# A change to a kernel

A Trainium2 kernel in raw Bass. Each change is traced through the code before it is run; then its result is given, and at the end why.

## The inputs

From the reference program:

~~~python
kernel_name = 'mk_prb_d1_jaxref_r8_7d6433'
~~~

The reference program's inputs, by name, type and shape:

~~~text
L0_attn_x: float32 [8, 512, 128]
L0_attn_W_Q: float32 [128, 128]
L0_attn_W_K: float32 [128, 128]
L0_attn_W_V: float32 [128, 128]
L0_attn_W_O: float32 [128, 128]
L0_ffn_Wg: float32 [8, 128]
L0_ffn_W1: float32 [8, 352, 128]
L0_ffn_W2: float32 [8, 128, 352]
L0_ffn_W3: float32 [8, 352, 128]
~~~

## The kernel

This version passes the check below. Parts that the changes do not touch are left out, as marked.

~~~python
from contextlib import ExitStack
import concourse.bass as bass
from concourse import mybir
F32 = mybir.dt.float32
BF16 = mybir.dt.bfloat16
I32 = mybir.dt.int32
ALU = mybir.AluOpType
ACT = mybir.ActivationFunctionType
AX = mybir.AxisListType
P = 128
B, L, D = 8, 512, 128
H, HD = 16, 8
NT = L // P
TILES = B * NT
E, HID, TOPK = 8, 352, 2
EPS = 1e-5
G = 4
GROUPS = H // G
STEPS = GROUPS * NT
PAIRS = H // 2
TERMS = 6
ROWS = 2 * TERMS * HD
MROWS = 2 * 3
RUNS = [(0, 3, 0), (3, 2, 1), (5, 1, 2)]
CHUNKS = -(-HID // P)
LAST = HID - (CHUNKS - 1) * P
XT = (TOPK * TILES * P + E * (P - 1)) // P
UNROLL = 8
BLANKS = 6
SLOT_TILES = XT + -XT % (4 * BLANKS)
ROW = D + 1
POOL_COMBINES = (2, 5)
DVE_COMBINES = [c for c in range(B) if c not in POOL_COMBINES]
USES = [
    (0, "A", "xnT", 2), (1, "A", "maxT", 1), (2, "A", "ctxT", -1), (2, "B", "v0", 2), (3, "A", "ctxnT", -1),
    (4, "A", "out", -1), (4, "B", "v1", 2), (5, "A", "maxT", 2), (6, "A", "ctxT", 0), (9, "A", "maxT", 3),
    (10, "A", "ctxT", 1), (10, "B", "q", 2), (11, "A", "qrot", 2), (11, "B", "k", 2), (12, "A", "krot", 2),
    (13, "A", "maxT", 4), (14, "A", "ctxT", 2),
]
PER_BATCH = len(USES)
LOOPED = B - 4
LATE = 2
ROUTE = B - LATE - 2
USES.append((14, "B", "count", 0))
ROUTED_AT = STEPS + 2
SEND_STEPS = [(b, s) for b in range(ROUTE + 1, B) for s in range(STEPS)
              if (b, s) > (ROUTE + 1, 2) and not (b == ROUTE + 1 and s >= 12)]
PER_STEP = 3
EXPERTS_AT = 10
def active(b, use):
    _, _, kind, rel = use
    if kind in ("maxT", "ctxT"):
        return 0 <= GROUPS * b + rel < GROUPS * B
    if kind == "count":
        return b == ROUTE
    return 0 <= b + rel < B
FIRST_BANK = {"xnT": 7, "v0": 0, "v1": 1, "q": 2, "qrot": 3, "k": 4, "krot": 5}
SHARES = [(0, NT), (NT, 2 * NT), (2 * NT, TILES)]
IDENTITY = 3
CONSTANTS = IDENTITY + 16
def place_of(h):
    return h % 2 * PAIRS + h // 2
ORDER = {}
for _b in range(-2, B + 1):
    for _u in USES:
        if active(_b, _u):
            ORDER[(_b, _u[2], _u[3])] = len(ORDER)
def at(base, slope, d):
    return base + slope * d if not isinstance(d, int) else base + slope * d
def block_kernel(nc, x, w_q, w_k, w_v, w_o, w_g, w1, w2, w3, cos_t, sin_t, own_head, out):
    with ExitStack() as ctx:
        def sb(name, shape, dt=F32):
            return ctx.enter_context(nc.sbuf_tensor(name, shape, dt))
        def sem(name):
            return ctx.enter_context(nc.semaphore(name))
        ps = ctx.enter_context(nc.psum_tensor("ps", [P, 8, 512], F32))
        ps_s = ps[:, 0:2, :]
        ps_m = ps[:, 2:6, :]
        ps_ctx = ps[:, 6, :]
        ps_misc = ps[:, 7, :]
        x_sb = sb("x_sb", [P, TILES, D])
        rows = sb("rows", [P, TILES, ROW])
        logits = sb("logits", [P, E, TILES])
        wqT, wkT = sb("wqT", [P, D]), sb("wkT", [P, D])
        wqr, wkr = sb("wqr", [P, D]), sb("wkr", [P, D])
        wvg = sb("wvg", [P, D + E])
        woT = sb("woT", [P, D])
        cos_sb, sin_sb = sb("cos_sb", [P, L]), sb("sin_sb", [P, L])
        ident = sb("ident", [P, P])
        ident_bf = sb("ident_bf", [P, P], BF16)
# ... lines 91 to 135 left out
        before = sb("before", [P, P], BF16)
# ... lines 137 to 143 left out
        hidT = [flat[:, 2 * HID + CHUNKS * P * i:2 * HID + CHUNKS * P * (i + 1)].rearrange("p (c n) -> p c n", n=P)
                for i in range(2)]
        y_sb = [v_stage[:, i, :] for i in range(4)]
        y_to = [sb(f"y_to{i}", [P, 1], I32) for i in range(UNROLL)]
        as_tiles = "p k (t d) -> p (k t) d"
        y_first = k_st[0][:].bitcast(F32).rearrange(as_tiles, d=D)
        y_second = [q_st[0][:].bitcast(F32).rearrange(as_tiles, d=D)[:, i:i + 2 * NT] for i in (0, 2 * NT)] + [
            a[:].rearrange(as_tiles, d=D) for a in (rope_a, rope_b)]
        slots = nc.dram_tensor("slots", (SLOT_TILES * P, ROW), F32).ap()
        results = nc.dram_tensor("results", ((2 * TILES + BLANKS) * P, D), F32).ap()
        terms = nc.dram_tensor("terms", (2, 2, TERMS, HD * H, L), BF16).ap()
# ... lines 155 to 159 left out
        pv_done, ctx_copied = sem("pv_done"), sem("ctx_copied")
        max_scores, max_found = sem("max_scores"), sem("max_found")
        max_split, max_rows = sem("max_split"), sem("max_rows")
        misc_filled, misc_emptied = sem("misc_filled"), sem("misc_emptied")
# ... lines 164 to 174 left out
        xt_loaded = [sem(f"xt_loaded{i}") for i in range(4)]
        y_sent = [sem(f"y_sent{i}") for i in range(4)]
        xT_made, xT_copied = sem("xT_made"), sem("xT_copied")
        gate_done, up_done = sem("gate_done"), sem("up_done")
        gate_made, hid_made = sem("gate_made"), sem("hid_made")
        hT_made, hidT_copied, y_made, y_copied = sem("hT_made"), sem("hidT_copied"), sem("y_made"), sem("y_copied")
        y_loaded = [sem(f"y_loaded{i}") for i in range(B // 2)]
        weights_known, combined, pool_combined, pool_sums = (
# ... lines 183 to 186 left out
        out_dram = out.rearrange("b (t p) d -> b p t d", p=P)
        def wait(eng, semaphore, value):
            if not isinstance(value, int):
                value = eng.to_reg(value)
                eng.wait_ge(x_first, 16)
            eng.wait_ge(semaphore, value)
        def use_no(b, kind, rel, d):
            return at(ORDER[(b, kind, rel)], PER_BATCH, d)
        def bank(b, kind):
            return ps[:, FIRST_BANK[kind] if b < 0 and kind in FIRST_BANK else 7, :]
        def uses(b, s, slot):
            if b == -1:
                when = [(7, "A") if u[2] in FIRST_BANK else u[:2] for u in USES]
            else:
                when = [u[:2] for u in USES]
            return [u for u, w in zip(USES, when) if w == (s, slot) and active(b, u)]
        def pipeline(eng, step, experts):
            for b in (-2, -1):
                for s in range(STEPS):
                    step(b, s, 0)
            for s in range(5):
                step(0, s, 0)
            with eng.Fori(0, LOOPED // 2) as it:
                for u in (0, 1):
                    for s in range(5, STEPS):
                        step(u, s, it * 2)
                    for s in range(5):
                        step(u + 1, s, it * 2)
            for b in range(LOOPED, B):
                for s in range(5 if b == LOOPED else 0, STEPS):
                    step(b, s, 0)
                    if (b, s) == (B - 1, EXPERTS_AT):
                        experts()
            for s in range(5):
                step(B, s, 0)
        def expert_loop(eng, tile):
            for j in range(UNROLL):
                tile(j, 0)
            with eng.Fori(1, XT // UNROLL) as it:
                for j in range(UNROLL):
                    tile(j, it * UNROLL)
            for j in range(XT // UNROLL * UNROLL, XT):
                tile(j, 0)
        def result(c, k):
            t = NT * c
            return y_first[:, t:t + NT] if k == 0 else y_second[c // 2][:, t % (2 * NT):t % (2 * NT) + NT]
        def peeled(j, d, n):
            return isinstance(d, int) and j < n
        @block.sync
        def _(sp):
# ... lines 237 to 244 left out
            def write_parts(b, d):
                if b >= 1:
                    wait(sp, stacks_loaded, at(4 * 16 * b, 64, d))
                for qk in (0, 1):
                    wait(sp, (q_split, k_split)[qk], at(b + 1, 1, d))
                    for t, n, part in RUNS:
                        src = parts[:, 0, 0:n, :] if qk == 0 else parts[:, 1, part:part + 1, :].to_broadcast([P, n, L])
                        sp.dma_start(terms[b % 2, qk, t:t + n].rearrange("t r l -> r t l"), src).then_inc(
                            (q_written, k_written)[qk], 16)
            def load_stacks(b, d):
                if b >= 2:
                    wait(sp, scores_made, at(4 * STEPS * (b - 1), 4 * STEPS, d))
                for qk in (0, 1):
                    wait(sp, (q_written, k_written)[qk], at(len(RUNS) * 16 * (b + 1), len(RUNS) * 16, d))
                    for hh in (0, 1):
                        rows_ = slice(hh * TERMS * HD, (hh + 1) * TERMS * HD)
                        dst = q_st[b % 2][rows_] if qk == 0 else k_st[b % 2][rows_, hh * PAIRS:(hh + 1) * PAIRS]
                        sp.dma_start(dst.rearrange("r p l -> r (p l)"), terms[b % 2, qk].rearrange(
                            "t (two d p) l -> two t d (p l)", two=2, d=HD)[hh]).then_inc(stacks_loaded, 16)
            def step(b, s, d):
                if s == 0 and -1 <= b < B - 1 and b != 0:
                    write_parts(b + 1, d)
                if s == 2 and -1 <= b < B - 1 and b != 0:
                    if b == -1:
                        sp.wait_ge(zeros_made, 2)
                    load_stacks(b + 1, d)
                if (b, s) == (-1, 4):
                    write_parts(1, 0)
                    load_stacks(1, 0)
                if s == 7 and 0 <= b < B:
                    load_expert(b, d)
                if s == 6 and 0 <= b < 4:
                    wait(sp, consts, CONSTANTS)
                    quarter = SLOT_TILES // 4
                    for i in range(0, quarter, BLANKS):
                        first = at((quarter * b + i) * P, quarter * P, d)
                        sp.dma_start(slots[bass.ds(first, BLANKS * P)].rearrange("(t p) n -> p t n", p=P),
                                     blank[:]).then_inc(slots_blank, 16)
                for u in USES:
                    if u[0] == s and u[2] == "maxT" and active(b, u):
                        grp, n = GROUPS * b + u[3], use_no(b, "maxT", u[3], d)
                        wait(sp, misc_emptied, n + 1)
                        pb = (b + u[3] // GROUPS) % 2
                        for pr in range(G // 2):
                            sp.dma_start(q_st[pb][ROWS:ROWS + MROWS, 2 * (u[3] % GROUPS) + pr, :],
                                         mrow[MROWS * pr:MROWS * (pr + 1), :]).then_inc(max_rows, 16)
                if (b, s) == (B - 1, EXPERTS_AT + 1):
                    load_results()
            def load_expert(e, d):
                ex = bass.ds(at(e, 1, d), 1)
                sp.dma_start(w1_sb[:, ex, :], w1[:, ex, :]).then_inc(ffn_w_loaded, 16)
                sp.dma_start(w3_sb[:, ex, :], w3[:, ex, :]).then_inc(ffn_w_loaded, 16)
                for c in range(CHUNKS):
                    n = P if c < CHUNKS - 1 else LAST
                    sp.dma_start(w2_sb[0:n, ex, c, :], w2[c * P:c * P + n, ex, :]).then_inc(ffn_w_loaded, 16)
            def load_results():
                for i in range(4):
                    sp.wait_ge(y_sent[i], 16 * len(range(i, XT, 4)))
                sp.wait_ge(scores_made, 4 * STEPS * (B - 1))
                n = 2 * NT
                for i in range(B // 2):
                    for k, dst in ((0, y_first[:, n * i:n * (i + 1)]), (1, y_second[i])):
                        src = results[(k * TILES + n * i) * P:(k * TILES + n * (i + 1)) * P]
                        sp.dma_start(dst, src.rearrange("(t p) d -> p t d", p=P)).then_inc(y_loaded[i], 16)
                for c in range(B - 1):
                    if c in POOL_COMBINES:
                        sp.wait_ge(pool_combined, POOL_COMBINES.index(c) + 1)
                    else:
                        sp.wait_ge(combined, DVE_COMBINES.index(c) + 1)
                    sp.dma_start(out_dram[c], x_sb[:, NT * c:NT * (c + 1), :]).then_inc(stored, 16)
            def experts():
                wait(sp, second_sent, 16 * TILES)
                def tile(j, d):
                    if not peeled(j, d, 4):
                        wait(sp, xT_copied, d + (j - 3))
                    sp.dma_start(xt[j % 4][:], slots[bass.ds((d + j) * P, P), :]).then_inc(
                        xt_loaded[j % 4], 16)
                expert_loop(sp, tile)
            pipeline(sp, step, experts)
            wait(sp, misc_emptied, len(ORDER))
            c = B - 1
            sp.dma_start(out_dram[c], x_sb[:, NT * c:NT * (c + 1), :]).then_inc(stored, 16)
            sp.wait_ge(stored, 16 * B)
        @block.tensor
        def _(pe):
            pe.wait_ge(w_loaded, 7 * 16)
            pe.wait_ge(consts, IDENTITY)
            def shared(b, u, d):
                kind, rel = u[2], u[3]
                n = use_no(b, kind, rel, d)
                misc = bank(b, kind)
                if kind == "qrot" and b == -2:
                    pe.wait_ge(rot_made, 1)
                if b < 0 and kind in FIRST_BANK and kind != "xnT":
                    pe.wait_ge(misc_emptied, ORDER[(b, "xnT", 2)] + 1)
                elif ORDER[(b, kind, rel)] > 0:
                    pe.wait_ge(misc_emptied, n)
                if kind == "maxT":
                    pe.wait_ge(max_split, at(GROUPS * b + rel + 1, GROUPS, d))
                    dst = misc.bitcast(BF16)
                    for qb in range(NT):
                        last = nc.tensor.transpose(dst[0:3 * G, qb * P:(qb + 1) * P],
                                                   msplit[:, qb].rearrange("p g t -> p (g t)"), ident_bf[:])
                elif kind == "ctxT":
                    pe.wait_ge(ctx_copied, at(GROUPS * b + rel + 1, GROUPS, d))
                    for qb in range(NT):
# ... lines 351 to 379 left out
            def late_rows():
                pe.wait_ge(late_made, 1)
                for t in range(LATE * NT):
                    last = nc.tensor.transpose(ps_s[:, t // NT, t % NT * P:(t % NT + 1) * P],
                                               rows[:, NT * (B - LATE) + t, 0:D], ident[:])
                last.then_inc(late_turned, 1)
            def late_router():
                pe.wait_ge(late_copied, 1)
                for t in range(LATE * NT):
                    last = nc.tensor.matmul(ps_s[:, 0, t * E:(t + 1) * E],
                                            probs[:, t // NT, t % NT * P:(t % NT + 1) * P], wvg[:, D:D + E],
                                            start=True, stop=True)
                last.then_inc(late_logits, 1)
            def step(b, s, d):
# ... lines 394 to 411 left out
                def score(j):
                    n = 4 * (STEPS * b + s) + j
                    if not live:
                        return
                    if n >= 2:
                        pe.wait_ge(probs_made, at(n - 1, 4 * STEPS, d))
                    h = G * g + j
                    nc.tensor.matmul(ps_s[:, j % 2, :], k_st[par][0:ROWS + MROWS, place_of(h), kb * P:(kb + 1) * P],
                                     q_st[par][0:ROWS + MROWS, h // 2, :],
                                     start=True, stop=True).then_inc(scores_made, 1)
                def maxima(half):
                    if not find:
                        return
                    h = G * mg + kb
                    m = 2 * (NT * grp + kb) + half
                    if m >= 2:
                        pe.wait_ge(max_found, at(m - 1, 2 * STEPS, d))
                    for qb in (2 * half, 2 * half + 1):
                        last = nc.tensor.matmul(ps_m[:, qb, :], q_st[mb][0:ROWS, h // 2, qb * P:(qb + 1) * P],
                                                k_st[mb][0:ROWS, place_of(h), :], start=True, stop=True)
                    last.then_inc(max_scores, 1)
                score(0)
                maxima(0)
                score(1)
                for u in uses(b, s, "A"):
                    shared(b, u, d)
                score(2)
                maxima(1)
                score(3)
                n = STEPS * b + s - 1
                if 0 <= n < STEPS * B:
                    pb, ps_ = (b if s else b - 1) % 2, (s - 1) % STEPS
                    pg, pk = ps_ // NT, ps_ % NT
                    pe.wait_ge(probs_made, at(4 * (n + 1), 4 * STEPS, d))
                    if pk == 0 and n >= NT:
                        pe.wait_ge(ctx_copied, at(n // NT, GROUPS, d))
                    if pk == 0 and pg == 0:
                        pe.wait_ge(v_placed, at(n // STEPS + 1, 1, d))
                    for j in range(G):
                        last = nc.tensor.matmul(ps_ctx[32 * j:32 * j + 32, :], v_st[pb][:, pk, G * pg + j, :],
                                                probs[:, 4 * (ps_ % 2) + j, :], start=(pk == 0), stop=(pk == NT - 1))
                    last.then_inc(pv_done, 1)
                for u in uses(b, s, "B"):
                    shared(b, u, d)
            def experts():
                pe.wait_ge(ffn_w_loaded, (2 + CHUNKS) * E * 16)
                pe.wait_ge(experts_known, 1)
                pe.wait_ge(misc_emptied, 1 + max(ORDER[(B - 1,) + u[2:]] for u in USES
                                                 if active(B - 1, u) and u[0] <= EXPERTS_AT))
                pe.wait_ge(probs_made, 4 * (STEPS * (B - 1) + EXPERTS_AT + 1))
                pe.wait_ge(max_found, 2 * STEPS * B)
                expert = [pe.alloc_register(f"expert{i}") for i in range(4)]
                def load_expert(j, d):
                    pe.reg_load(expert[j % 4], ex_i[0:1, bass.ds(d + j, 1)])
                def expert_of(j):
                    return pe.snap(expert[j % 4], min_val=0, max_val=E - 1)
                def turn(j, d):
                    pe.wait_ge(xt_loaded[j % 4], at(16 * (j // 4 + 1), 4, d))
                    if not peeled(j, d, 1):
                        pe.wait_ge(xT_copied, d + j)
                    nc.tensor.transpose(ps[:, 7, 0:P], xt[j % 4][:, 0:D], ident[:]).then_inc(xT_made, 1)
                def up(j, e, k):
                    nc.tensor.matmul(ps[:, 2 * (j % 2) + k, 0:HID], xT[j % 4],
                                     (w1_sb, w3_sb)[k][:, bass.ds(e, 1), :].rearrange("p a n -> p (a n)"),
                                     start=True, stop=True).then_inc((gate_done, up_done)[k], 1)
                def turn_hidden(j, d):
                    pe.wait_ge(hid_made, d + (j + 1))
                    if not peeled(j, d, 1):
                        pe.wait_ge(hidT_copied, d + j)
                    for c in range(CHUNKS):
                        m = P if c < CHUNKS - 1 else LAST
                        last = nc.tensor.transpose(ps[0:m, 4, c * P:(c + 1) * P], hid[j % 2][:, c * P:c * P + m],
                                                   ident[:])
                    last.then_inc(hT_made, 1)
                def down(j, d):
                    e = expert_of(j)
                    pe.wait_ge(hidT_copied, d + (j + 1))
                    if not peeled(j, d, 1):
                        pe.wait_ge(y_copied, d + j)
                    for c in range(CHUNKS):
                        m = P if c < CHUNKS - 1 else LAST
                        last = nc.tensor.matmul(ps[:, 5, 0:D], hidT[j % 2][0:m, c, :],
                                                w2_sb[0:m, bass.ds(e, 1), c, :].rearrange("p a n -> p (a n)"),
                                                start=(c == 0), stop=(c == CHUNKS - 1))
                    last.then_inc(y_made, 1)
                def tile(j, d):
                    e = expert_of(j)
                    pe.wait_ge(xT_copied, d + (j + 1))
                    if not peeled(j, d, 2):
                        pe.wait_ge(hid_made, d + (j - 1))
                    up(j, e, 0)
                    up(j, e, 1)
                    if not (isinstance(d, int) and j == XT - 1):
                        load_expert(j + 1, d)
                    if not peeled(j, d, 2):
                        down(j - 2, d)
                    if not (isinstance(d, int) and j >= XT - 2):
                        turn(j + 2, d)
                    if not peeled(j, d, 1):
                        turn_hidden(j - 1, d)
                load_expert(0, 0)
                turn(0, 0)
                turn(1, 0)
                expert_loop(pe, tile)
                down(XT - 2, 0)
                turn_hidden(XT - 1, 0)
                down(XT - 1, 0)
                pe.wait_ge(y_copied, XT)
            pipeline(pe, step, experts)
        @block.scalar
        def _(act):
            def shared(b, u, d):
# ... lines 524 to 537 left out
                else:
# ... lines 539 to 543 left out
                    if b + rel < B - LATE:
                        last = nc.scalar.copy(logits[:, :, bass.ds(at(NT * (b + rel) + t0, NT, d), 2)],
                                              both[:, :, D:D + E].rearrange("p t e -> p e t"))
                    last.then_inc(misc_emptied, 1)
            def step(b, s, d):
# ... lines 549 to 551 left out
                def exps(j0, j1):
                    for j in range(j0, j1):
                        n = 4 * (STEPS * b + s) + j
                        if j % 4 == 0 and n >= 8:
                            act.wait_ge(pv_done, at(n // 4 - 1, STEPS, d))
                        act.wait_ge(scores_made, at(n + 1, 4 * STEPS, d))
                        nc.scalar.activation(probs[:, n % 8, :], ps_s[:, j % 2, :], ACT.Exp,
                                             scale=float(HD) ** -0.5).then_inc(probs_made, 1)
                if live:
                    exps(0, 1)
                for u in uses(b, s - 1, "B"):
                    shared(b, u, d)
                n = STEPS * b + s - 1
                if n >= NT and n % NT == 0 and n // NT <= GROUPS * B:
                    copy_context(n // NT - 1, b, d)
# ... lines 567 to 582 left out
            def deviations(no):
                t0, t1 = SHARES[no]
                act.wait_ge(var_made, no + 1)
                nc.scalar.activation(root[:, t0:t1], var[:, t0:t1], ACT.Sqrt).then_inc(root_made, 1)
            def copy_context(grp, b, d):
                act.wait_ge(pv_done, at(NT * (grp + 1), STEPS, d))
                if grp >= 1:
                    act.wait_ge(misc_filled, ctx_use(grp - 1, b, d) + 1)
                nc.scalar.copy(ctx_sb[:], ps_ctx[:]).then_inc(ctx_copied, 1)
            def ctx_use(grp, b, d):
                for (bb, kind, rel), n in ORDER.items():
                    if kind == "ctxT" and GROUPS * bb + rel == grp:
                        return at(n, PER_BATCH, d)
            def experts():
                def tile(j, d):
                    act.wait_ge(gate_done, d + (j + 1))
                    if not peeled(j, d, 2):
                        act.wait_ge(hid_made, d + (j - 1))
                    nc.scalar.activation(gate[j % 2], ps[:, 2 * (j % 2), 0:HID], ACT.Silu).then_inc(gate_made, 1)
                    if not peeled(j, d, 1):
                        back(j - 1, d)
                def back(j, d):
                    act.wait_ge(hT_made, d + (j + 1))
                    if not peeled(j, d, 2):
                        act.wait_ge(y_made, d + (j - 1))
                    nc.scalar.copy(hidT[j % 2][:, 0:CHUNKS - 1, :],
                                   ps[:, 4, 0:(CHUNKS - 1) * P].rearrange("p (c n) -> p c n", n=P))
                    nc.scalar.copy(hidT[j % 2][0:LAST, CHUNKS - 1, :],
                                   ps[0:LAST, 4, (CHUNKS - 1) * P:CHUNKS * P]).then_inc(hidT_copied, 1)
                expert_loop(act, tile)
                back(XT - 1, 0)
            pipeline(act, step, experts)
        @block.vector
        def _(dve):
            count = [0]
            def link(ins, per=None):
                ins.then_inc(dve_seq, 1)
                return ins
# ... lines 621 to 627 left out
            PER = GROUPS
            def statistics(no):
# ... lines 630 to 638 left out
                dve.wait_ge(dve_seq, base + 2)
                nc.vector.tensor_scalar(var[:, t0:t1], mv[:, t0:t1, 1], EPS, None, ALU.add).then_inc(var_made, 1)
                dve.wait_ge(root_made, no + 1)
                nc.vector.reciprocal(rstd[:, t0:t1], root[:, t0:t1]).then_inc(stat_seq, 1)
# ... lines 643 to 646 left out
                dve.wait_ge(dve_seq, base + 4)
                nc.vector.tensor_scalar(root[:, t0:t1], root[:, t0:t1], 0.5, None, ALU.mult).then_inc(stat_seq, 1)
                dve.wait_ge(stat_seq, 3 * no + 2)
                nc.vector.reciprocal(rstd[:, t0:t1], root[:, t0:t1]).then_inc(stat_seq, 1)
                dve.wait_ge(stat_seq, 3 * no + 3)
            def rotated_weights():
                dve.wait_ge(w_loaded, 7 * 16)
                for src, dst in ((wqT, wqr), (wkT, wkr)):
                    s2, d2 = (a[:].rearrange("p (n two h) -> p n two h", two=2, h=PAIRS) for a in (src, dst))
                    nc.vector.tensor_scalar(d2[:, :, 0, :], s2[:, :, 1, :], -1.0, None, ALU.mult)
                    last = nc.vector.tensor_copy(d2[:, :, 1, :], s2[:, :, 0, :])
                last.then_inc(rot_made, 1)
            def layer_norm(b, d):
# ... lines 660 to 668 left out
                for t in range(NT):
                    nt = bass.ds(at(NT * (b + 2) + t, NT, d), 1)
                    last = nc.vector.tensor_scalar(xn[:, t, :], x_sb[:, nt, :].rearrange("p a n -> p (a n)"),
                                                   mv[:, nt, 0], rstd[:, nt], ALU.subtract, ALU.mult)
# ... lines 673 to 675 left out
            def split(qk):
                a, rs = rope_a[:, qk, :], rest[:, qk, :]
                then(nc.vector.tensor_tensor(a, a, rope_b[:, qk, :], ALU.add))
                then(nc.vector.tensor_copy(parts[:, qk, 0, :], a))
                then(nc.vector.tensor_tensor(rs, a, parts[:, qk, 0, :], ALU.subtract))
                then(nc.vector.tensor_copy(parts[:, qk, 1, :], rs))
                nc.vector.tensor_tensor(parts[:, qk, 2, :], rs, parts[:, qk, 1, :], ALU.subtract).then_inc(
                    (q_split, k_split)[qk], 1)
            def shared(b, u, d):
# ... lines 685 to 698 left out
                elif kind == "out":
                    sl = x_sb[:, bass.ds(at(NT * (b + rel), NT, d), NT), :]
                    if b + rel == B - 1:
                        dve.wait_ge(combined, len(DVE_COMBINES))
# ... lines 703 to 715 left out
            def step(b, s, d):
                g, kb = s // NT, s % NT
                grp = GROUPS * b + g + 2
                def reduce(half):
                    m = 2 * (NT * grp + kb) + half
                    dve.wait_ge(max_scores, at(m + 1, 2 * STEPS, d))
                    nc.vector.tensor_reduce(negm[:, g % 2, 2 * half:2 * half + 2, kb],
                                            ps_m[:, 2 * half:2 * half + 2, :], axis=AX.X, op=ALU.max,
                                            negate=True).then_inc(max_found, 1)
                if 0 <= grp < GROUPS * B:
                    if kb == 0 and grp >= 2:
# ... lines 727 to 738 left out
                if (b, s) == (-1, 7):
                    statistics(2)
                r = STEPS * (b - ROUTE) + s
                if r == 5:
                    shift_logits()
# ... lines 744 to 751 left out
                if r == ROUTED_AT + 4:
                    weigh()
                i = STEPS * (b - B + 1) + s - EXPERTS_AT - 2
                if 0 <= i < len(DVE_COMBINES):
                    combine(DVE_COMBINES[i])
            chain = [0]
            def then(ins):
                chain[0] += 1
                ins.then_inc(r_seq, 1)
                dve.wait_ge(r_seq, chain[0])
            def by_tile(a):
                return a.rearrange("p e t -> p t e")
            def over_e(a, n=E):
                return a.rearrange("p (one t) -> p one t", one=1).to_broadcast([P, n, TILES])
            def over_t(a):
                return a.rearrange("p (e one) -> p e one", one=1).to_broadcast([P, E, TILES])
            def shift_logits():
                dve.wait_ge(misc_emptied, ORDER[(B - LATE - 3, "v1", 2)] + 1)
                dve.wait_ge(logits_kept, 1)
                then(nc.vector.tensor_reduce(r_sum[:], by_tile(logits[:]), axis=AX.X, op=ALU.max))
                nc.vector.tensor_tensor(r_s[:], logits[:], over_e(r_sum[:]), ALU.subtract).then_inc(r_shift, 1)
            def scores():
                dve.wait_ge(r_exp, 1)
                then(nc.vector.tensor_reduce(r_sum[:], by_tile(r_e[:]), axis=AX.X, op=ALU.add))
                then(nc.vector.reciprocal(r_sum[:], r_sum[:]))
                then(nc.vector.tensor_tensor(r_s[:], r_e[:], over_e(r_sum[:]), ALU.mult))
            def choose(k, half):
                one_hot = (r_first, r_second)[k]
                if half == 0:
                    dve.wait_ge(consts, CONSTANTS)
                    then(nc.vector.tensor_reduce(r_top[:, k, :], by_tile(r_s[:]), axis=AX.X, op=ALU.max))
                    then(nc.vector.tensor_tensor(r_eq[:], r_s[:], over_e(r_top[:, k, :]), ALU.is_equal))
                    then(nc.vector.tensor_tensor(r_eq[:], r_eq[:], over_t(io_e[:]), ALU.mult))
                    return
                then(nc.vector.tensor_reduce(r_at[:], by_tile(r_eq[:]), axis=AX.X, op=ALU.min))
                then(nc.vector.tensor_tensor(one_hot[:], over_t(io_e[:]), over_e(r_at[:]), ALU.is_equal))
                if k == 0:
# ... lines 789 to 791 left out
            def place():
                total = ps_misc[:, E * TILES:2 * E * TILES]
                flat = r_cum[:].rearrange("p e t -> p (e t)")
                then(nc.vector.tensor_tensor_scan(flat, total, r_zero[:], 0.0, ALU.add, ALU.add))
                then(nc.vector.tensor_copy(cum_e[:, 1:E + 1], r_cum[:, :, TILES - 1]))
                then(nc.vector.tensor_tensor(flat, flat, total, ALU.subtract))
                nc.vector.tensor_tensor(flat, flat, ps_misc[:, 0:E * TILES], ALU.add).then_inc(misc_emptied, 1)
            def find_slots(share):
                if share == 0:
                    then(nc.vector.tensor_tensor(n_e[:], cum_e[:, 1:E + 1], cum_e[:, 0:E], ALU.subtract))
                    then(nc.vector.tensor_tensor(r_cmp[:], over_t(n_e[:]), over_e(io_n[:]), ALU.is_gt))
                    then(nc.vector.tensor_reduce(tl_e[:], r_cmp[:], axis=AX.X, op=ALU.add))
                    then(nc.vector.tensor_tensor_scan(tinc_e[:], tl_e[:], r_zero[:, 0:E], 0.0, ALU.add, ALU.add))
                if share == 1:
# ... lines 806 to 811 left out
                if share == 2:
                    then(nc.vector.tensor_reduce(slot_f[:, 0, :], by_tile(r_cmp[:]), axis=AX.X, op=ALU.add))
                    then(nc.vector.tensor_tensor(r_cmp[:], r_second[:], r_cum[:], ALU.mult))
                    then(nc.vector.tensor_reduce(slot_f[:, 1, :], by_tile(r_cmp[:]), axis=AX.X, op=ALU.add))
                    nc.vector.tensor_copy(slot[:], slot_f[:]).then_inc(slots_known, 1)
                if share == 3:
                    then(nc.vector.tensor_tensor(
                        ex_cmp[:], io_x[0:1, :].rearrange("p (x one) -> p x one", one=1).to_broadcast([1, XT, E - 1]),
                        tinc_e[0:1, 0:E - 1].rearrange("p (one e) -> p one e", one=1).to_broadcast([1, XT, E - 1]),
                        ALU.is_ge))
                    then(nc.vector.tensor_reduce(ex_f[:], ex_cmp[:], axis=AX.X, op=ALU.add))
                    nc.vector.tensor_copy(ex_i[:], ex_f[:]).then_inc(experts_known, 1)
            def weigh():
                then(nc.vector.tensor_tensor(r_sum[:], r_top[:, 0, :], r_top[:, 1, :], ALU.add))
                then(nc.vector.tensor_scalar(r_sum[:], r_sum[:], 1e-20, None, ALU.add))
                then(nc.vector.reciprocal(r_sum[:], r_sum[:]))
                nc.vector.tensor_tensor(r_w[:, 0, :], r_top[:, 0, :], r_sum[:], ALU.mult).then_inc(weights_known, 1)
                nc.vector.tensor_tensor(r_w[:, 1, :], r_top[:, 1, :], r_sum[:], ALU.mult).then_inc(weights_known, 1)
                dve.wait_ge(weights_known, 2)
            def combine(c):
                dve.wait_ge(y_loaded[c // 2], 32)
                dve.wait_ge(misc_emptied, ORDER[(B - 1, "out", -1)] + 1)
                for k in (0, 1):
                    for t in range(NT):
                        x_t = x_sb[:, NT * c + t, :]
                        last = nc.vector.scalar_tensor_tensor(x_t, result(c, k)[:, t], r_w[:, k, NT * c + t:NT * c + t + 1],
                                                              x_t, op0=ALU.mult, op1=ALU.add)
                    if k == 0:
                        then(last)
                last.then_inc(combined, 1)
            def experts():
                def copy_xT(j, d):
                    dve.wait_ge(xT_made, d + (j + 1))
                    if not peeled(j, d, UNROLL):
                        dve.wait_ge(y_sent[j % 4], at(16 * (j // 4 - 1), 4, d))
                    nc.vector.tensor_copy(y_to[j % UNROLL][:], xt[j % 4][:, D:D + 1].bitcast(I32))
                    if not peeled(j, d, 4):
                        dve.wait_ge(up_done, d + (j - 3))
                    nc.vector.tensor_copy(xT[j % 4], ps[:, 7, 0:P]).then_inc(xT_copied, 1)
                def copy_y(j, d):
                    dve.wait_ge(y_made, d + (j + 1))
                    if not peeled(j, d, 4):
                        dve.wait_ge(y_sent[j % 4], at(16 * (j // 4), 4, d))
                    nc.vector.tensor_copy(y_sb[j % 4], ps[:, 5, 0:D]).then_inc(y_copied, 1)
                def tile(j, d):
                    dve.wait_ge(gate_made, d + (j + 1))
                    dve.wait_ge(up_done, d + (j + 1))
                    if not peeled(j, d, 2):
                        dve.wait_ge(hT_made, d + (j - 1))
                    nc.vector.tensor_tensor(hid[j % 2], gate[j % 2], ps[:, 2 * (j % 2) + 1, 0:HID],
                                            ALU.mult).then_inc(hid_made, 1)
                    if not peeled(j, d, 2):
                        copy_y(j - 2, d)
                    if not (isinstance(d, int) and j >= XT - 2):
                        copy_xT(j + 2, d)
                copy_xT(0, 0)
                copy_xT(1, 0)
                expert_loop(dve, tile)
                copy_y(XT - 2, 0)
                copy_y(XT - 1, 0)
            nc.vector.memset(r_zero[:], 0.0)
            nc.vector.memset(ones_bf[:], 1.0)
            then(nc.vector.memset(cum_e[:, 0:1], 0.0))
            pipeline(dve, step, experts)
        @block.gpsimd
        def _(pool):
            made = [0]
            def then(ins):
                made[0] += 1
                ins.then_inc(consts, 1)
                pool.wait_ge(consts, made[0])
            then(nc.gpsimd.memset(ident[:], 0.0))
            then(nc.gpsimd.affine_select(out=ident[:], in_=ident[:], compare_op=ALU.not_equal, fill=1.0, base=0,
# ... lines 885 to 888 left out
            def more_constants():
                for i in (0, 1):
                    v = v_st[i][:].rearrange("p k h c -> p (k h) c")
                    then(nc.gpsimd.memset(v[:, :, HD:32], 0.0))
                    then(nc.gpsimd.memset(v[:, :, HD:HD + 1], 1.0))
                then(nc.gpsimd.memset(before[:], 1.0))
                then(nc.gpsimd.affine_select(out=before[:], in_=before[:], compare_op=ALU.is_gt, fill=0.0, base=0,
                                             pattern=[[1, P]], channel_multiplier=-1))
                for n, base, step_, dst in ((E, -E, 1, io_e), (TILES, 0, P, io_n), (XT, 0, 1, io_x)):
                    then(nc.gpsimd.iota(io_i[:, 0:n], pattern=[[step_, n]], base=base, channel_multiplier=0))
                    then(nc.gpsimd.tensor_copy(dst[:], io_i[:, 0:n]))
                then(nc.gpsimd.iota(dest[:], pattern=[[P, TILES]], base=0, channel_multiplier=1))
                then(nc.gpsimd.tensor_copy(rows[:, :, D].bitcast(I32), dest[:]))
                then(nc.gpsimd.memset(blank[:], 0.0))
                then(nc.gpsimd.iota(blank[:, :, D].bitcast(I32), pattern=[[P, BLANKS]], base=2 * TILES * P,
                                    channel_multiplier=1))
                assert made[0] == CONSTANTS
            M_LINKS, S_LINKS = 3, 4
            seq_at, tot = {}, 0
            for bb in range(-2, B + 1):
                for ss in range(STEPS):
                    if ss % NT == 0 and 0 <= GROUPS * bb + ss // NT + 1 < GROUPS * B:
                        seq_at[("m", bb, ss)] = tot
# ... lines 912 to 915 left out
            PER = GROUPS * M_LINKS + 2 * S_LINKS
            def link(ins, base, i, d):
                ins.then_inc(pool_seq, 1)
                wait(pool, pool_seq, at(base + i, PER, d))
            def step(b, s, d):
                g, kb = s // NT, s % NT
                grp = GROUPS * b + g + 1
                if kb == 0 and 0 <= grp < GROUPS * B:
                    base = seq_at[("m", b, s)]
                    wait(pool, max_found, at(2 * NT * (grp + 1), 2 * STEPS, d))
                    if grp >= 1:
                        bb, rel = (b, g) if g else (b - 1, GROUPS)
                        wait(pool, misc_filled, use_no(bb, "maxT", rel, d) + 1)
                    src = negm[:, (g + 1) % 2]
                    link(nc.gpsimd.tensor_copy(msplit[:, :, :, 0], src), base, 1, d)
                    link(nc.gpsimd.tensor_tensor(mrest[:], src, msplit[:, :, :, 0], ALU.subtract), base, 2, d)
                    link(nc.gpsimd.tensor_copy(msplit[:, :, :, 1], mrest[:]), base, 3, d)
                    nc.gpsimd.tensor_tensor(msplit[:, :, :, 2], mrest[:], msplit[:, :, :, 1],
                                            ALU.subtract).then_inc(max_split, 1)
                if s == 1 and 0 <= b + 1 < B:
                    wait(pool, misc_emptied, use_no(b - 1, "krot" if b <= 0 else "v1", 2, d) + 1)
                    if b >= 1:
                        wait(pool, pv_done, at(STEPS * b, STEPS, d))
                    last = None
                    for t in range(NT):
                        last = nc.gpsimd.tensor_copy(v_st[(b + 1) % 2][:, t, :, 0:HD],
                                                     v_stage[:, t, :].rearrange("p (h c) -> p h c", h=H))
                    last.then_inc(v_placed, 1)
                if s == (2 if b >= 0 else 8) and 0 <= b + 2 < B - LATE:
                    wait(pool, xn_made, at(b + 3, 1, d))
                    nc.gpsimd.tensor_copy(rows[:, bass.ds(at(NT * (b + 2), NT, d), NT), 0:D],
                                          xn[:]).then_inc(rows_kept, 1)
                if (b, s) in SEND_STEPS:
                    send(SEND_STEPS.index((b, s)))
                if s == (12 if b >= 0 else 9) and 1 <= b + 2 < B:
                    base = seq_at[("s", b)]
                    for qk, kind in ((0, "qrot"), (1, "krot")):
                        wait(pool, (q_written, k_written)[qk], at(len(RUNS) * 16 * (b + 2), len(RUNS) * 16, d))
                        wait(pool, misc_emptied, use_no(b, "krot" if b == -1 else kind, 2, d) + 1)
                        a, r = rope_a[:, qk, :], rest[:, qk, :]
                        link(nc.gpsimd.tensor_tensor(a, a, rope_b[:, qk, :], ALU.add), base, 1, d)
                        link(nc.gpsimd.tensor_copy(parts[:, qk, 0, :], a), base, 2, d)
                        link(nc.gpsimd.tensor_tensor(r, a, parts[:, qk, 0, :], ALU.subtract), base, 3, d)
                        link(nc.gpsimd.tensor_copy(parts[:, qk, 1, :], r), base, 4, d)
                        nc.gpsimd.tensor_tensor(parts[:, qk, 2, :], r, parts[:, qk, 1, :], ALU.subtract).then_inc(
                            (q_split, k_split)[qk], 1)
                        base += S_LINKS
                if (b, s) == (-2, 12):
                    more_constants()
                if (b, s) == (-1, 10):
                    pool.wait_ge(stat_seq, 3 * len(SHARES))
                    for t in range(NT * (B - LATE), TILES):
                        last = nc.gpsimd.tensor_scalar(rows[:, t, 0:D], x_sb[:, t, :], mv[:, t:t + 1, 0],
                                                       rstd[:, t:t + 1], ALU.subtract, ALU.mult)
                    last.then_inc(late_made, 1)
            def send(i):
                for n in range(i * PER_STEP, min((i + 1) * PER_STEP, 2 * TILES)):
                    k, t = n // TILES, n % TILES
                    if n == 0:
                        pool.wait_ge(slots_known, 1)
                        pool.wait_ge(slots_blank, 16 * (SLOT_TILES // BLANKS))
                        pool.wait_ge(rows_kept, B - LATE)
                        pool.wait_ge(late_made, 1)
                    if n == TILES:
                        pool.wait_ge(first_sent, 16 * TILES)
                        nc.gpsimd.iota(rows[:, :, D].bitcast(I32), pattern=[[P, TILES]], base=TILES * P,
                                       channel_multiplier=1).then_inc(dest_moved, 1)
                        pool.wait_ge(dest_moved, 1)
                    nc.gpsimd.indirect_dma_start(
                        out=slots, out_offset=bass.IndirectOffsetOnAxis(ap=slot[:, k, t:t + 1], axis=0),
                        in_=rows[:, t, :], in_offset=None).then_inc((first_sent, second_sent)[k], 16)
            def experts():
                def tile(j, d):
                    wait(pool, y_copied, d + (j + 1))
                    nc.gpsimd.indirect_dma_start(
                        out=results, out_offset=bass.IndirectOffsetOnAxis(ap=y_to[j % UNROLL][:], axis=0),
                        in_=y_sb[j % 4], in_offset=None).then_inc(y_sent[j % 4], 16)
                expert_loop(pool, tile)
                for i, c in enumerate(POOL_COMBINES):
                    pool.wait_ge(weights_known, 2)
                    pool.wait_ge(y_loaded[c // 2], 32)
                    pool.wait_ge(misc_emptied, ORDER[(B - 1, "out", -1)] + 1)
                    x_c = x_sb[:, NT * c:NT * (c + 1), :]
                    for k in (0, 1):
                        w = r_w[:, k, NT * c:NT * (c + 1)].rearrange("p (t one) -> p t one", one=1)
                        nc.gpsimd.tensor_tensor(result(c, k), result(c, k), w.to_broadcast([P, NT, D]),
                                                ALU.mult).then_inc(pool_sums, 1)
                    for k in (0, 1):
                        pool.wait_ge(pool_sums, 3 * i + 2 + k)
                        nc.gpsimd.tensor_tensor(x_c, result(c, k), x_c, ALU.add).then_inc(
                            (pool_sums, pool_combined)[k], 1)
            pipeline(pool, step, experts)
INS = ["x", "w_q", "w_k", "w_v", "w_o", "w_g", "w1", "w2", "w3", "cos_t", "sin_t", "own_head"]
def kernel(L0_attn_x, L0_attn_W_Q, L0_attn_W_K, L0_attn_W_V, L0_attn_W_O, L0_ffn_Wg, L0_ffn_W1, L0_ffn_W2, L0_ffn_W3):
    import numpy as np
    import concourse.bacc as bacc
    from concourse.bass_utils import run_bass_kernel_spmd
    inv = np.float32(1.0) / np.float32(10000.0) ** (np.arange(0, HD, 2, dtype=np.float32) / np.float32(HD))
    angle = np.outer(inv, np.arange(L, dtype=np.float32)).astype(np.float32)
    cos_t, sin_t = (np.tile(np.repeat(f(angle), 2 * PAIRS, axis=0), (2, 1)).astype(np.float32)
                    for f in (np.cos, np.sin))
    own_head = np.zeros((2, 3, 2, PAIRS, L // 2), np.uint32)
    own_head[0, :, 0] = own_head[1, :, 1] = 0x3F803F80
    own_head = own_head.view(np.float32).reshape(MROWS, H, L // 2)
    def lay(a, *axes):
        return np.ascontiguousarray(np.transpose(np.asarray(a), axes))
    def by_dimension(w):
        return lay(np.asarray(w).reshape(PAIRS, 2, HD, D), 3, 1, 2, 0).reshape(D, D)
    arrays = dict(x=np.ascontiguousarray(L0_attn_x), w_q=by_dimension(L0_attn_W_Q), w_k=by_dimension(L0_attn_W_K),
                  w_v=lay(L0_attn_W_V, 1, 0), w_o=lay(L0_attn_W_O, 1, 0), w_g=lay(L0_ffn_Wg, 1, 0),
                  w1=lay(L0_ffn_W1, 2, 0, 1), w2=lay(L0_ffn_W2, 2, 0, 1), w3=lay(L0_ffn_W3, 2, 0, 1),
                  cos_t=cos_t, sin_t=sin_t, own_head=own_head)
    nc = bacc.Bacc("TRN2", target_bir_lowering=False, num_devices=1)
    args = [nc.dram_tensor(f"in_{n}", arrays[n].shape, F32, kind="ExternalInput").ap() for n in INS]
    out = nc.dram_tensor("out", (B, L, D), F32, kind="ExternalOutput").ap()
    block_kernel(nc, *args, out)
    r = run_bass_kernel_spmd(nc, [{f"in_{n}": arrays[n] for n in INS}], core_ids=[0])
    return r.results[0]["out"]
~~~

## The check

Each version is built for the chip and then run in the instruction-level simulator with its race detector on. The run must end, and the outputs must be finite and agree with the reference within bounds. A version can fail by a data race, a semaphore race, a deadlock, NaN or inf, wrong values, a read of memory that it has not written, or a refusal by the build. The simulator fills memory that was never written with NaN and refuses most reads of bytes that still belong to an earlier tile. The race detector takes semaphore waits and drains, with what follows from them, as order. Queue order serves between TensorE's matmuls and transposes, except in the row-tile case below; on another engine it does not order a compute instruction's write after an earlier compute instruction's read, whatever the distance. It also counts as data races, when nothing orders them, two engines on one PSUM bank and 32-partition quadrant, reads included; two matmuls from different row tiles of one tiling mode into one bank and quadrant; and two Pool instructions in which different Q7 cores both read or both write the same 16 partitions, the cores being counted from each operand's start partition. A wait on an engine's compute instruction covers its earlier compute instructions. Most reads of SBUF or PSUM bytes last written under another tensor's name are refused, padding included.

## Change 1, to the kernel above

~~~diff
--- before.py
+++ after.py
@@ -46,7 +46,7 @@
 SEND_STEPS = [(b, s) for b in range(ROUTE + 1, B) for s in range(STEPS)
               if (b, s) > (ROUTE + 1, 2) and not (b == ROUTE + 1 and s >= 12)]
 PER_STEP = 3
-EXPERTS_AT = 10
+EXPERTS_AT = 4
 def active(b, use):
     _, _, kind, rel = use
     if kind in ("maxT", "ctxT"):
~~~

### Trace

1. The diff has one hunk: `EXPERTS_AT` goes from 10 to 4.
 - `pipeline`: each engine calls `experts()` after step (7, 4).
 - SP: `load_results()` moves to (7, 5).
 - PE: the `u[0] <= EXPERTS_AT` filter and the `probs_made` count in `experts()` change.
 - DVE: `i = STEPS * (b - B + 1) + s - EXPERTS_AT - 2` changes.
 - Touched: `ffn_w_loaded`, `max_found`, `misc_emptied`, `probs_made`, banks 0 to 5 and 7, and the timing of `xt`.

2. Are all token rows sent before SP waits `second_sent` for 16 * 32 = 512? `ROUTE` is 4. `SEND_STEPS` holds (5, 3) to (5, 11), nine steps, then all of b = 6 and b = 7. Three sends a step for 64 sends takes 22 steps, so index 21 is (6, 12). That lies before (7, 4) on Pool, and the wait can be met.

3. PE's `probs_made` wait becomes 4 * (16*7 + 4 + 1) = 468. PE issues `score(3)` at (7, 4) with n = 4*116 + 3 = 467, and ACT makes exactly the 468th exp in that same step, before its own `experts()`. This count is consistent.

4. PE's `misc_emptied` wait takes the largest order among active uses at s <= 4 for b = 7. The uses with rel = 2 are inactive. `(4, "A", "out", -1)` remains, together with earlier maxT and ctx entries. PE issues "out" in slot A of (7, 4). The bodies that empty it are partly left out, so no more is claimed here.

5. Are all expert weights issued by then? PE's first line in `experts()` is `pe.wait_ge(ffn_w_loaded, (2 + CHUNKS) * E * 16)`. `CHUNKS` is 3, so the value is 5 * 8 * 16 = 640. SP calls `load_expert(b, d)` under `if s == 7 and 0 <= b < B`. Each call has two DMAs plus three for w2, each adding 16, hence 80. First trip (0, 7) gives 80, middle trip (3, 7) gives 320, and (6, 7) gives 560. The eighth call is at (7, 7), which gives 640.

6. With the old value 10, (7, 7) came before the expert phase. With 4, SP enters `experts()` after (7, 4), with only 560 issued. SP can leave only by finishing its tiles. Tiles 0 to 3 load `xt` without a wait on `xT_copied`. At j = 4, `wait(sp, xT_copied, d + (j - 3))` needs 1.

7. Who raises `xT_copied`? DVE does in `copy_xT`, after `dve.wait_ge(xT_made, d + (j + 1))`. `xT_made` comes from PE's `turn`, called after PE's wait for 640. So PE waits for SP's (7, 7) loads, while SP waits for DVE, which waits for PE. The cycle closes on every schedule: no printed line issues the eighth expert elsewhere, and the printed calls already sum exactly to 640.

8. Does PE have a second blocked wait? `pe.wait_ge(max_found, 2 * STEPS * B)` needs 256. The reducer uses grp = 4b + g + 2. At (7, 4) this is grp 31, kb 0, whose second half is m = 2 * (124 + 0) + 1 = 249, so the count reaches 250. The remaining six reductions, m = 250 to 255, belong to (7, 5), (7, 6) and (7, 7). Their matmuls are issued by PE itself in `maxima`, after `experts()` returns. PE would thus wait for results of its own later instructions, even if the weights were present.

9. Could the other engines get past it? ACT's `tile(0)` waits `gate_done` 1, and Pool's `tile(0)` waits `y_copied` 1. Both descend from PE's expert matmuls. DVE sits in `copy_xT(0, 0)`. None can reach step (7, 5).

10. Could a race be met earlier? SP now writes `xt[0]` to `xt[3]` while the last attention steps are unfinished, and the bytes behind `xt` are in left-out lines, so an overlap cannot be decided. PE's expert writes to banks 0 to 5 and the DVE combines never start. `load_results()` at (7, 5) is not reached either, so its loads over `k_st[0]` and `q_st[0]` do not matter.

11. The certain faults are the 640 against 560 on `ffn_w_loaded`, met first on PE, and the 256 against 250 on `max_found` behind it. An early overwrite through `xt` is only a possibility in unseen lines. The forecast is a hang, with all five engines stopped at the start of the expert phase.

Verdict before the run: it deadlocks (chance of passing: 1 in 100).

### Result

The version deadlocked.

~~~text
DeadlockException: Deadlock detected!
simulate(): machine quiescent with 13 timeline(s) still parked — deadlock:
  Core 0: DVE waits for PE, PE waits for SP, SP waits for DVE.
  The program has branches, so an instruction said to be still to come may never run.
  Core 0: DVE is stuck at I-7525 (TensorCopy, kernel.py:847): xT_made (Sem154) is 0 and must be >= 1. PE I-3292 (Matmult, kernel.py:472) would add 1, but comes 3 instructions after I-3288, where PE is stuck; 22 more instructions would add to it.
  Core 0: PE is stuck at I-3288 (EventSemaphore, just before kernel.py:465): ffn_w_loaded (Sem103) is 560 and must be >= 640. SP I-599 (DMACopy, kernel.py:295) would add 16, but comes 61 instructions a
~~~

## Trying a fix

Steps 5 to 7 found it: SP's (7, 7) load is the missing 80 between `ffn_w_loaded` 560 and 640; the cut message closes the same cycle. Step 8's `max_found` 256 against 250 lies behind it. The load must come earlier, and that wait must count only reductions already fed.

~~~diff
--- before.py
+++ after.py
@@ -272,5 +272,5 @@
                     write_parts(1, 0)
                     load_stacks(1, 0)
-                if s == 7 and 0 <= b < B:
+                if s == (min(7, EXPERTS_AT) if b == B - 1 else 7) and 0 <= b < B:
                     load_expert(b, d)
                 if s == 6 and 0 <= b < 4:
@@ -460,5 +460,5 @@
                                                  if active(B - 1, u) and u[0] <= EXPERTS_AT))
                 pe.wait_ge(probs_made, 4 * (STEPS * (B - 1) + EXPERTS_AT + 1))
-                pe.wait_ge(max_found, 2 * STEPS * B)
+                pe.wait_ge(max_found, min(2 * STEPS * B, 2 * (STEPS * (B - 1) + EXPERTS_AT + 1 + 2 * NT)))
                 expert = [pe.alloc_register(f"expert{i}") for i in range(4)]
                 def load_expert(j, d):
~~~

Expert 7 is issued at (7, 4), making 640, and `max_found` waits for 2 * 125 = 250, which covers every read of banks 2 to 5 so far. Later maxima follow PE's wait for all `y_copied`. `load_results()` now holds SP before its `maxT` rows of (7, 9), but DVE's combine at (7, 10) does not need those. Unseen aliases behind `xt` and the unseen emptying of "out" remain the risks; a pass is likelier than not. Chance of passing: 72 in 100.

The patched version passed the check.

The run confirms a cure for the simulator's check; the patched version was not run on a chip. `EXPERTS_AT = 4` stays. The last expert's loads lose three attention steps of lead, from (7, 7) before a phase after (7, 10) to (7, 4) directly before it. The new `max_found` bound was not tested alone. The race detector found no race through `xt`, and "out" is emptied in time.

## Why change 1 failed

The rule comes from the code: each engine runs its stream in order, so an increment placed behind a blocked wait never comes if that wait depends on it. The value 10 protected PE's opening waits on `ffn_w_loaded` and `max_found`, since the last weight load and the last reductions at (7, 7) came before the expert phase.

A chip would hang too (not run): the Trainium skill's page on debugging hangs names an unsatisfiable set of semaphore waits as a cause.

The trace in hindsight. The forecast was right. Steps 5 to 7 decided it; the printed message confirms the totals, DVE's wait on `xT_made` and the ring of engines, while SP's wait on `xT_copied` and the share of each expert rest on the code. Step 8's second fault recounts correctly but was not reached in the failing run. The patched version meets it by a lower bound on `max_found`, leaving the later reductions for after the expert phase. Steps 4 and 10 met left-out lines and rightly left their points open; step 8 also leans on the unprinted definitions behind `maxima`. The failing run settles the hang but not the `xt` question; the patched version's pass, with the expert phase still after (7, 4), shows no race there.

To carry over. When a phase is moved earlier inside an in-order pipeline, recount every total its opening waits demand against the increments issued before the new point, and check whether the remaining ones sit behind waits on that same phase.
